# A change to a kernel

A Trainium2 kernel in raw Bass. Each change is traced through the code before it is run; then its result is given, and at the end why.

## The inputs

The reference program's inputs, by name, type and shape:

~~~text
L0_attn_x: float32 [8, 512, 256]
L0_attn_sf_w: float32 [256, 256]
L0_attn_sf_b: float32 [256]
L0_attn_mask: float32 [256, 256]
L0_attn_wq: float32 [256, 256]
L0_attn_bq: float32 [256]
L0_attn_wk: float32 [256, 256]
L0_attn_bk: float32 [256]
L0_attn_wv: float32 [256, 256]
L0_attn_bv: float32 [256]
L0_attn_wo: float32 [256, 256]
L0_attn_bo: float32 [256]
L0_attn_ff1_w: float32 [1024, 256]
L0_attn_ff1_b: float32 [1024]
L0_attn_ff2_w: float32 [256, 1024]
L0_attn_ff2_b: float32 [256]
L0_attn_g1: float32 [256]
L0_attn_b1: float32 [256]
L0_attn_g2: float32 [256]
L0_attn_b2: float32 [256]
L0_attn_g3: float32 [256]
L0_attn_b3: float32 [256]
L0_ffn_centroids: float32 [8, 256]
L0_ffn_ln_g: float32 [8, 256]
L0_ffn_ln_b: float32 [8, 256]
L0_ffn_w1: float32 [8, 1024, 256]
L0_ffn_b1: float32 [8, 1024]
L0_ffn_w2: float32 [8, 256, 1024]
L0_ffn_b2: float32 [8, 256]
~~~

## The kernel

This version passes the check below. Parts that the changes do not touch are left out, as marked.

~~~python
from contextlib import ExitStack
import concourse.bass as bass
from concourse import mybir
ALU = mybir.AluOpType
ACT = mybir.ActivationFunctionType
AX = mybir.AxisListType
F32 = mybir.dt.float32
BF16 = mybir.dt.bfloat16
I32 = mybir.dt.int32
U32 = mybir.dt.uint32
P = 128
NB, S, H = 8, 512, 256
NT = S // P
KD = H // P
NH, D = 16, 16
FF = 4 * H
FM = FF // P
NG = 4
GPAIRS = NH // 8
STEPS = 9
NE = 8
N_TOK = NB * S
QT = P // 4
NQ = P // QT
PART_ROWS = (slice(0, 2 * QT), slice(2 * QT, 3 * QT), slice(3 * QT, P))
NP = len(PART_ROWS)
PART_OF = (0, 0, 1, 2)
N_SLOT = (N_TOK + NE * (P - 1)) // P
XW = H + 4
EPS = 1e-5
UN, WN, XN, EN = 3, 4, 6, 4
N_CUT = 5
N_EARLY = -(-(N_CUT * S - NE * (P - 1)) // P)
N_FULL = -(-(N_TOK - NE * (P - 1)) // P)
N_MIX = -(-((N_TOK + NE * (QT - 1)) // QT - NQ * N_FULL) // NQ)
N_TILE = N_FULL + N_MIX
N_LATE = N_TILE - N_EARLY
MIXED = {N_EARLY + i: (i + 1) * N_MIX // N_LATE for i in range(N_LATE) if (i + 2) * N_MIX // N_LATE > (i + 1) * N_MIX // N_LATE}
FULL = {j: j - sum(i < j for i in MIXED) for j in range(N_TILE) if j not in MIXED}
assert list(MIXED.values()) == list(range(N_MIX)) and NE <= (NQ - 2) * N_MIX
N_TAB = (N_EARLY, N_FULL - N_EARLY, N_MIX, 2 * N_MIX)
UNIT = (P, P, 2 * QT, QT)
N_MOST = max(N_TAB)
assert N_MOST <= N_SLOT
C_G1, C_B1, C_G2, C_B2, C_G3, C_B3, C_BQ, C_BK, C_F1B, C_ME, C_MO = 0, 2, 4, 6, 8, 10, 12, 14, 16, 24, 25
NCOL = 26
C_DESC = 2 * P + S
NCON = C_DESC + 2 * NT * NE + NT
SLC_LE = NE * 32
SLC_J = SLC_LE + NE * NE + N_SLOT * NE
E_G, E_B, E_B1, E_B2 = 0, 2, 4, 12
EW = 12 + H
KT = P // 2
NKT = S // KT
PIECES = (((0, 0, 0),), ((0, 1, 64), (0, 7, 0)), ((0, 6, 0), (0, 2, 128)), ((0, 5, 0), (0, 3, 192)),
          ((0, 4, 0), (1, 4, 256)),
          ((1, 0, 0),), ((1, 1, 64), (1, 7, 0)), ((1, 6, 0), (1, 2, 128)), ((1, 5, 0), (1, 3, 192)))
MASKED = ((KT, 0), (2 * KT, 5 * KT), (3 * KT, 3 * KT), (4 * KT, 0), (KT, 0))
N_MASK, TRIANGLES = 7, (0, 3, 5, 6)
WEIGHED = ((0, (0,)), (1, (0, 1)), (2, (0, 1)), (3, (0, 1)), (4, (0,)), (4, (1,)), (5, (0,)), (6, (0, 1)), (7, (0, 1)),
           (8, (0, 1)))
AVS = len(WEIGHED)
FIRST, LAST = (0, 5), (4, 9)
VISITS = {3: (0, 1, 2), 5: (3, 4), 7: (5, 6, 7)}
VISITS0 = {2: (0,), 3: (1,), 4: (2,), 5: (3, 4), 7: (5, 6), 8: (7,)}
BUFFERS0, BUFFERS = (0, 1, 2, 3, 0, 1, 2, 3, 0), (0, 1, 2, 0, 1, 2, 0, 1, 0)
UNITS = ((0,), (1, 2), (3, 4), (5,), (6, 7), (8, 9), (10, 11), (12,), (13,))
UNITS1 = ((), (0, 1, 2)) + UNITS[2:]
N_ARENA = 16320
N_RING = KD * FF
LANE = 16
NORMS = ("ln1", "ln2", "ln3", "ln4")
class Count:
    def __init__(self):
        self.n = 0
    def up(self):
        self.n += 1
        return self.n
def build(nc, x, sfw, sfm, wq, wk, wv, wo, ff1, ff2, cent, rows, cols, consts, slotc, w1, w2, epack, out):
    xs_dram = nc.dram_tensor("token_store", (N_TOK + P, XW), F32, kind="Internal").ap()
    table = nc.dram_tensor("slot_table", ((NE + 1) * N_TOK * LANE, 1), I32, kind="Internal").ap()
    with ExitStack() as ctx:
        def sb(name, shape, dt=F32):
            return ctx.enter_context(nc.sbuf_tensor(name, shape, dt))
        def sem(name):
            return ctx.enter_context(nc.semaphore(name))
        ps = ctx.enter_context(nc.psum_tensor("ps", [P, 8, 512], F32))
        w2_sb = sb("w2_sb", [P, NE * FM * H])
        wts = sb("wts", [P, 4 * KD * H])
        arena = sb("arena", [P, N_ARENA])
        w1_ring = [wts[:, :]] + [arena[:, u * N_RING:(u + 1) * N_RING] for u in range(WN - 1)]
        con = sb("con", [P, NCON])
        nhalf = sb("nhalf", [P, NT])
        eps4 = sb("eps4", [P, NT])
        spare = sb("spare", [P, 4])
        s_w1 = [sem(f"s_w1{u}") for u in range(WN + 2)]
        s_w2, s_xstore, s_pad, s_tab = sem("s_w2"), sem("s_xstore"), sem("s_pad"), sem("s_tab")
        s_scat = [sem(f"s_scat{t}") for t in range(NT)]
        ident = con[:, 0:P]
        tri_u = con[:, P:2 * P]
        causal = con[:, 2 * P:2 * P + S]
        desc8 = con[:, C_DESC:C_DESC + NT * NE].rearrange("p (t e) -> p t e", t=NT)
        ebase = con[:, C_DESC + NT * NE:C_DESC + NT * NE + NE]
        tok0 = con[:, NCON - NT:NCON]
        sfT, wqT, wkT, wvT = (wts[:, i * KD * H:(i + 1) * KD * H].rearrange("p (k h) -> p k h", k=KD) for i in range(4))
        slc = con[0:1, P:P + 32 + NE * NE + N_SLOT]
        k128, jj = slc[:, 0:32], slc[:, 32 + NE * NE:]
        le = slc[:, 32:32 + NE * NE].rearrange("p (e f) -> p e f", e=NE)
        tmp = con[0:1, P + 256:P + 256 + NE * 32]
        wv_heads = wvT.rearrange("p k (h g d) -> p k h g d", g=2, d=D)
        woT = sb("woT", [P, KD, H])
        ff1T = sb("ff1T", [P, KD, FF])
        ff2T = sb("ff2T", [P, FM, H])
        centT = sb("centT", [P, KD, 32])
        affT = sb("affT", [P, NT, 32])
        col = sb("col", [P, NCOL])
        bkm = sb("bkm", [P, KD, 2])
        triu_b = sb("triu_b", [P, P], BF16)
        ones_b = sb("ones_b", [P, P], BF16)
        bvp = sb("bvp", [P, NH // 2, D])
        padid = sb("padid", [P, (NE + 1) * N_TOK // P], I32)
        parts, at = {}, 0
        for name, size in (("kT", KD * 2 * S), ("att", 2 * 4 * S), ("xin", NT * H), ("x1", NT * H), ("rowb", 4 * H),
                           ("qT", KD * S), ("mask", N_MASK * KT), ("vA", NT * NH * 32), ("nT", 2 * S), ("nD", S),
                           ("ctxT", KD * S), ("xkf", NT * H)):
            parts[name] = arena[:, at:at + size]
            at += size
        assert at == N_ARENA and KD * 2 * S + 2 * 4 * S == 3 * N_RING
        xin, xkf, x1 = (parts[n].rearrange("p (t h) -> p t h", h=H) for n in ("xin", "xkf", "x1"))
        mask = parts["mask"]
        rowb = parts["rowb"].rearrange("p (k h) -> p k h", k=4)
        qT = parts["qT"].rearrange("p (k s) -> p k s", k=KD)
        kT = parts["kT"].rearrange("p (k t g c) -> p k t g c", k=KD, t=NKT, g=2)
        vA = parts["vA"].rearrange("p (t h c) -> p t h c", t=NKT, h=NH // 2)
        att = parts["att"].rearrange("p (b f s) -> p b f s", b=2, f=4)
        nT = parts["nT"].rearrange("p (g q c) -> p g q c", g=2, c=32)
        nD = parts["nD"].rearrange("p (q c) -> p q c", c=32)
        ctxT = parts["ctxT"].rearrange("p (k s) -> p k s", k=KD)
        qT1 = w2_sb[:, (NE - 2) * FM * H:(NE - 2) * FM * H + KD * S].rearrange("p (k s) -> p k s", k=KD)
        kT1 = w2_sb[:, (NE - 1) * FM * H:].rearrange("p (k t g c) -> p k t g c", k=KD, t=NKT, g=2)
        avg = att[:, 0, 0, 0:P]
        b1b = att[:, 0, 1, 0:KD * P].rearrange("p (k q) -> p k q", k=KD)
        warm = att[:, 1, 0, :]
        x3x2 = sb("x3x2", [P, KD * S + NT * H])
        xT3 = x3x2[:, 0:KD * S].rearrange("p (k s) -> p k s", k=KD)
        x2 = x3x2[:, KD * S:].rearrange("p (t h) -> p t h", t=NT)
        den = sb("den", [P, 2, S // 32])
        rden = sb("rden", [P, 2, S // 32])
        r2xhT = sb("r2xhT", [P, 2 * NT * H + KD * S])
        r2 = r2xhT[:, 0:NT * H].rearrange("p (t h) -> p t h", t=NT)
        xhT = r2xhT[:, NT * H:]
        xh = xhT[:, 0:NT * H].rearrange("p (t h) -> p t h", t=NT)
        xT = xhT[:, NT * H:].rearrange("p (k s) -> p k s", k=KD)
        hT = sb("hT", [P, FM, S])
        w1_ring += [hT[:, u * FM // 2:(u + 1) * FM // 2, :].rearrange("p f s -> p (f s)") for u in range(2)]
        w2_copy = [ff1T[:, :, :].rearrange("p k f -> p (k f)"), ff2T[:, :, :].rearrange("p f h -> p (f h)"), x3x2[:, :],
                   r2xhT[:, 0:2 * NT * H]]
        hrow = xT[:, :, :].rearrange("p k s -> p (k s)")
        sfM = hT[:, 0, :].rearrange("p (k h) -> p k h", k=KD)
        sfG = hT[:, 1, :].rearrange("p (k h) -> p k h", k=KD)
        zrow = hT[:, 2, 0:XW]
        x4 = sb("x4", [P, NT, XW])
        x4T = xT
        xT0 = xT
        ohf = sb("ohf", [P, NT, NE])
        amax2 = sb("amax2", [P, NT])
        oh = sb("oh", [P, NT + 2, NE], BF16)
        base = sb("base", [P, NE])
        posf = sb("posf", [P, NT, NE])
        pos1 = sb("pos1", [P, NT])
        posi = sb("posi", [P, NT], U32)
        tokf = sb("tokf", [P, NT])
        toki = sb("toki", [P, NT], I32)
        cnt, full, til, end, beg, upto, ntaken, wh = (
            sb(n, [1, NE]) for n in ("cnt", "full", "til", "end", "beg", "upto", "ntaken", "wh"))
        extra, nhalves = sb("extra", [1, NE]), sb("nhalves", [1, NE])
        ind, onh = (sb(n, [1, N_MOST, NE]) for n in ("ind", "onh"))
        tabf = sb("tabf", [1, 3, N_MOST])
        over = sb("over", [1, N_MOST])
        tabs = [sb(f"tab{k}", [1, 3 * n], I32) for k, n in enumerate(N_TAB)]
# ... lines 181 to 185 left out
        def weights(b, n):
            u = (BUFFERS if b else BUFFERS0)[n]
            if u < 2:
                return att[:, u, :, :]
            return xhT[:, :].rearrange("p (f s) -> p f s", f=4) if b else hT[:, 4 * u - 8:4 * u - 4, :]
        def released(n):
            return 1 + max(w for w, (k, _) in enumerate(WEIGHED) if k == n)
        def wait_weights(eng, b, n):
            buffers = BUFFERS if b else BUFFERS0
            had = [k for k in range(n) if buffers[k] == buffers[n]]
            if had:
                eng.wait_ge(s_av, AVS * b + released(had[-1]))
            elif b:
                eng.wait_ge(s_av, AVS * b)
            if n == 2 and b == 0:
                eng.wait_ge(s_pad, 16)
            if n == 2 and b:
                eng.wait_ge(s_T["ln3"], 2 * b)
                eng.wait_ge(s_v, 2 * b + 2)
                eng.wait_ge(s_k, 2 * b + 2)
                if b > 1:
                    eng.wait_ge(s_af, b - 1)
        s_load_s, s_load, s_load_a, s_load_f = sem("s_load_s"), sem("s_load"), sem("s_load_a"), sem("s_load_f")
        s_load_c, s_load_i, s_load_r = sem("s_load_c"), sem("s_load_i"), sem("s_load_r")
        s_slc = sem("s_slc")
        s_x = sem("s_x")
        s_warm, s_fill, s_const, s_sfg, s_sfc, s_copied, s_pa0, s_mask = (
            sem(f"s_{n}") for n in ("warm", "fill", "const", "sfg", "sfc", "copied", "pa0", "mask"))
        s_pa, s_pb, s_xb2, s_r2 = sem("s_pa"), sem("s_pb"), sem("s_xb2"), sem("s_r2")
        s_var = {w: sem(f"s_var_{w}") for w in NORMS}
        s_eps = {w: sem(f"s_eps_{w}") for w in NORMS}
        s_rs = {w: sem(f"s_rs_{w}") for w in NORMS}
        s_nm0, s_nm = sem("s_nm0"), sem("s_nm")
        s_xh = {w: sem(f"s_xh_{w}") for w in NORMS}
        s_T = {w: sem(f"s_T_{w}") for w in NORMS}
        s_Te = {w: sem(f"s_Te_{w}") for w in NORMS}
        s_Td = {w: sem(f"s_Td_{w}") for w in NORMS}
        s_xT, s_xTe, s_sf, s_x1 = sem("s_xT"), sem("s_xTe"), sem("s_sf"), sem("s_x1")
        s_q, s_k, s_v = sem("s_q"), sem("s_k"), sem("s_v")
        s_qe, s_ke, s_ve = sem("s_qe"), sem("s_ke"), sem("s_ve")
        s_s, s_sd, s_sa, s_av = sem("s_s"), sem("s_sd"), sem("s_sa"), sem("s_av")
        s_nT = sem("s_nT")
        s_cT, s_wo, s_x2 = sem("s_cT"), sem("s_wo"), sem("s_x2")
        s_f1, s_f1e = sem("s_f1"), sem("s_f1e")
        s_f2, s_r3 = sem("s_f2"), sem("s_r3")
        s_af, s_oh, s_rk, s_pos = sem("s_af"), sem("s_oh"), sem("s_rk"), sem("s_pos")
        h_T, h_Te = sem("h_T"), sem("h_Te")
        s_dve = sem("s_dve")
        def row(k):
            return rowb[:, k, :].unsqueeze(1).broadcast_to([P, NT, H])
        def halves(bank):
            return ps[:, bank, :].rearrange("p (t h) -> p t h", t=2)
        def quarter(bank, t):
            return ps[:, bank + t // 2, (t % 2) * H:(t % 2) * H + H]
        ids = sb("ids", [P, N_TILE], I32)
        R = range(UN)
        def ring(at, size, count):
            return [arena[:, at + u * size:at + (u + 1) * size] for u in range(count)]
        at = 3 * N_RING
        ep = ring(at, EW + 12 * (NP - 1), EN)
        at += EN * (EW + 12 * (NP - 1))
        xg = ring(at, XW, 4)
        at += 4 * XW
        sxh = ring(at, H, 2)
        at += 2 * H
        sxT = ring(at, KD * P, 1)
        assert at + KD * P <= 3 * N_RING + 2 * NT * H + 4 * H
        at = 3 * N_RING + 2 * NT * H + 4 * H
        sxT += ring(at, KD * P, 2)
        sxh += ring(at + 2 * KD * P, H, 1)
        at += 2 * KD * P + H
        xx = ring(at, H, UN)
        at += UN * H
        xg += ring(at, XW, 2)
        at += 2 * XW
        hTs = ring(at, FM * P, UN)
        at += UN * FM * P
        rr = ring(at, H, UN)
        at += UN * H
        oo = ring(at, H, UN)
        assert at + UN * H <= N_ARENA
        sxT = [v.rearrange("p (k s) -> p k s", k=KD) for v in sxT]
        shT = [v.rearrange("p (f s) -> p f s", f=FM) for v in hTs]
        ex = [sb(f"ex{u}", [P, 1]) for u in R]
        al = [sb(f"al{u}", [P, 1]) for u in R]
        sst = [[sb(f"est{k}{u}", [P, 6]) for u in R] for k in range(2)]
        smv = [[sb(f"emv{k}{u}", [P, 2]) for u in R] for k in range(2)]
        srs = [[sb(f"ers{k}{u}", [P, 1]) for u in R] for k in range(2)]
        d_ids = [sem(f"d_ids{u}") for u in range(XN)]
        d_ep = [sem(f"d_ep{u}") for u in range(EN)]
        d_xg = [sem(f"d_xg{u}") for u in range(XN)]
        d_out = [sem(f"d_out{u}") for u in R]
        m_ha, m_hb, m_Ta, m_Tb, m_add, m_add2, m_w2 = (sem(f"m_{n}") for n in ("ha", "hb", "Ta", "Tb", "add", "add2", "w2"))
        w1_of, before, turn_w1, queue, used = {}, {}, {}, list(range(WN)), {}
        for j in range(N_TILE):
            if j == 2 * WN:
                queue = [WN, WN + 1] + queue
            w1_of[j] = [queue.pop(0) for _ in range(NP if j in MIXED else 1)]
            queue += w1_of[j]
            before[j] = [used[u][-1] if u in used else -1 for u in w1_of[j]]
            for u in w1_of[j]:
                used.setdefault(u, []).append(j)
            turn_w1[j] = [16 * len(used[u]) for u in w1_of[j]]
        p_ex, p_xx, p_e1, p_al = (sem(f"p_{n}") for n in ("ex", "xx", "e1", "al"))
        p_var, p_eps, p_rs, p_st = ([sem(f"p_{n}{k}") for k in range(2)] for n in ("var", "eps", "rs", "st"))
        p_xh, p_xT, p_xTe, p_l1a, p_l1d = (sem(f"p_{n}") for n in ("xh", "xT", "xTe", "l1a", "l1d"))
        p_hTa, p_hTd, p_l2, p_y, p_pre, p_o = (sem(f"p_{n}") for n in ("hTa", "hTd", "l2", "y", "pre", "o"))
        def turn(j, ring=UN):
            return 16 * (j // ring + 1)
        def turn_of(j, ring, parts):
            return 16 * sum(parts if i in MIXED else 1 for i in range(j % ring, j + 1, ring))
        def quarter_rows(q):
            return slice(q * QT, (q + 1) * QT)
        def columns_of(part):
            return EW + 12 * (part - 1) if part else 0
        def pe_keep_warm(eng, bank, count):
            for _ in range(count):
                eng.matmul(ps[:, bank, :].rearrange("p (c q) -> p c q", c=4), ident,
                           ident.unsqueeze(1).broadcast_to([P, 4, P]), start=True, stop=True)
        def pe_transposes(eng, src, banks, done):
            for kd in range(KD):
                for t in range(NT):
                    last = eng.transpose(ps[:, banks[kd], t * P:(t + 1) * P], src[:, t, kd * P:(kd + 1) * P], ident)
                last.then_inc(done, 1)
# ... lines 310 to 324 left out
        def pe_x_T(eng, b, kd, bank):
            eng.wait_ge(s_x, 16 * (b + 1))
            if b:
                eng.wait_ge(s_r3, 2 * (b - 2) + 1)
            if b and kd:
                eng.wait_ge(s_xTe, 2 * b + 1)
            for t in range(NT):
                last = eng.transpose(ps[:, bank, t * P:(t + 1) * P], xin[:, t, kd * P:(kd + 1) * P], ident)
            last.then_inc(s_xT, 1)
# ... lines 334 to 343 left out
        def pe_ln2_T(eng, b, bank=0):
            for i in range(2):
                eng.wait_ge(s_xh["ln2"], 2 * b + i + 1)
                for kd in range(KD):
                    for t in (2 * i, 2 * i + 1):
                        last = eng.transpose(ps[:, bank + kd, t * P:(t + 1) * P], xh[:, t, kd * P:(kd + 1) * P], ident)
                    if i:
                        last.then_inc(s_T["ln2"], 1)
# ... lines 352 to 369 left out
        def pe_ahead_x_T(eng):
            eng.wait_ge(s_x, 2 * 16)
            for kd in range(KD):
                for t in range(NT):
                    last = eng.transpose(ps[:, 6 + kd, t * P:(t + 1) * P], xin[:, t, kd * P:(kd + 1) * P], ident)
                last.then_inc(s_xT, 1)
        def pe_ahead_head(eng, w, m, bank, done):
            for kd in range(KD):
                last = eng.matmul(ps[:, bank, :], w[:, kd, m * P:(m + 1) * P], xT[:, kd, :], start=kd == 0, stop=kd == KD - 1)
            last.then_inc(done, 1)
# ... lines 380 to 451 left out
        def pe_proj_o(eng, b):
            eng.wait_ge(s_cT, 2 * b + 2)
            for t in range(NT):
                for kd in range(KD):
                    last = eng.matmul(quarter(4, t), ctxT[:, kd, t * P:(t + 1) * P], woT[:, kd, :], start=kd == 0,
                                      stop=kd == KD - 1)
                if t % 2:
                    last.then_inc(s_wo, 1)
        def pe_ln3_T(eng, b):
            eng.wait_ge(s_xh["ln3"], b + 1)
            if b:
                eng.wait_ge(s_r3, 2 * b)
            else:
                eng.wait_ge(s_qe, 4)
            pe_transposes(eng, xh, (6, 7), s_T["ln3"])
# ... lines 467 to 476 left out
        def pe_ffn2_part(eng, b, t, part):
            for m in part:
                last = eng.matmul(quarter(6, t), hT[:, m, t * P:(t + 1) * P], ff2T[:, m, :], start=m == 0,
                                  stop=m == FM - 1)
            if t % 2 and FM - 1 in part:
                last.then_inc(s_f2, 1)
        def pe_ffn2(eng, b, t, half):
            if t == 0 and half == 0:
                eng.wait_ge(s_f1e, FM * b + FM)
            pe_ffn2_part(eng, b, t, range(4 * half, 4 * half + 4))
        def pe_unit(eng, f, k):
            if k < FM:
                pe_ffn1(eng, f, k)
            else:
                pe_ffn2(eng, f, (k - FM) // 2, k % 2)
        def pe_ln4_T(eng, g):
            eng.wait_ge(s_xh["ln4"], g + 1)
            pe_transposes(eng, x4, (4, 5), s_T["ln4"])
        def pe_affinity_tiles(eng, bank):
            for kd in range(KD):
                for s in range(4):
                    last = eng.matmul(ps[32 * s:32 * s + 32, bank, 0:P].rearrange("p (t i) -> p t i", t=NT), centT[:, kd, :],
                                      x4T[:, kd, :].rearrange("p (t q i) -> p t q i", t=NT, q=4)[:, :, s, :],
                                      start=kd == 0, stop=kd == KD - 1, skip_group_check=True)
            return last
        def pe_affinity(eng, g):
            eng.wait_ge(s_Te["ln4"], g + 1)
            eng.wait_ge(s_Td["ln4"], g + 1)
            pe_affinity_tiles(eng, 5).then_inc(s_af, 1)
# ... lines 506 to 516 left out
        def pe_late_affinity(eng):
            eng.wait_ge(h_Te, 2)
            pe_affinity_tiles(eng, 7).then_inc(s_af, 1)
        def pe_rank(eng, g, bank=5):
            eng.wait_ge(s_oh, g + 1)
            def sums(t):
                return ps[:, bank, P + t * NE:P + (NT + 1) * NE]
            def chosen(t):
                return oh[:, t:t + NT + 1, :].rearrange("p t e -> p (t e)")
# ... lines 526 to 530 left out
        def slot_pe_x_T(eng, j):
            u = j % UN
            eng.wait_ge(p_xh, j + 1)
            if j:
                eng.wait_ge(p_xTe, j)
            for kd in range(KD):
                last = eng.transpose(ps[:, 6, kd * P:(kd + 1) * P], sxh[u][:, kd * P:(kd + 1) * P], ident)
            last.then_inc(p_xT, 1)
# ... lines 539 to 569 left out
        def slot_pe_between(eng, then):
            if then < N_TILE:
                slot_pe_x_T(eng, then)
            if then - 1 in MIXED:
                mixed_pe_turn(eng, then - 1)
        def mixed_pe_layer1(eng, j):
            u, b0 = j % UN, 2 * (j % 2)
            for p in range(NP):
                eng.wait_ge(s_w1[w1_of[j][p]], turn_w1[j][p])
            eng.wait_ge(p_xTe, j + 1)
# ... lines 580 to 588 left out
        def mixed_pe_turn(eng, j):
            b0, i = 2 * (j % 2), MIXED[j]
            for k, (ready, done) in enumerate(((m_ha, m_Ta), (m_hb, m_Tb))):
                eng.wait_ge(ready, i + 1)
                for f in range(4):
                    last = eng.transpose(ps[:, b0 + k, f * P:(f + 1) * P], hrow[:, (4 * k + f) * P:(4 * k + f + 1) * P], ident)
                last.then_inc(done, 1)
        def mixed_pe_layer2(eng, j, then):
# ... lines 597 to 599 left out
            eng.wait_ge(p_y, j - 1)
            eng.wait_ge(m_w2, NP * (MIXED[j] + 1))
            for f in range(FM):
                if f == 4:
                    slot_pe_between(eng, then)
                for q in range(NQ):
                    w = w2_copy[(NP * MIXED[j] + PART_OF[q]) % len(w2_copy)]
                    last = eng.matmul(ps[quarter_rows(q), 4 + j % 2, 0:H], shT[u][:, f, quarter_rows(q)],
                                      w[:, f * H:(f + 1) * H], start=f == 0, stop=f == FM - 1, skip_group_check=True)
            last.then_inc(p_l2, 1)
        def slot_pe_weights(eng, j):
            if j == N_EARLY:
                eng.wait_ge(s_tab, 2)
            return slot_entry(eng, j, 0, (NE - 1) * FM * H)
# ... lines 614 to 720 left out
        def dve_row_stats(eng, w, src, half):
            for t in (2 * half, 2 * half + 1):
                last = eng.bn_stats(stats[w][:, t, :], src[:, t, 0:H])
            return last
        def dve_mean_var(eng, w, last):
            last.then_inc(s_dve, 1)
            eng.wait_ge(s_dve, dve.up())
            for t in range(NT):
                last = eng.bn_aggr(mv[w][:, t, :], stats[w][:, t, :])
            last.then_inc(s_var[w], 1)
        def dve_normalise(eng, b, w, src, dst):
            eng.wait_ge(s_rs[w], b + 1)
            for t in range(NT):
                last = eng.tensor_scalar(dst[:, t, 0:H], src[:, t, 0:H], mv[w][:, t, 0:1], rstd[w][:, t:t + 1],
                                         ALU.subtract, ALU.mult)
            last.then_inc(s_xh[w], 1)
        def dve_ln1_stats(eng, b):
            eng.wait_ge(s_x, 16 * (b + 1))
            dve_row_stats(eng, "ln1", xin, 0)
            dve_mean_var(eng, "ln1", dve_row_stats(eng, "ln1", xin, 1))
        def dve_first_constants(eng):
            eng.wait_ge(s_fill, 1)
            eng.wait_ge(s_load_c, 16)
            eng.tensor_copy(triu_b[:, :], tri_u)
            eng.tensor_copy(tokf[:, :], tok0).then_inc(s_pos, 1)
            for kd in range(KD):
                eng.tensor_tensor(bkm[:, kd, :], col[:, C_ME:C_ME + 2], col[:, C_BK + kd:C_BK + kd + 1].broadcast_to([P, 2]),
                                  ALU.mult)
            eng.tensor_copy(base[:, :], ebase).then_inc(s_copied, 1)
# ... lines 750 to 784 left out
        def dve_ln2(eng, b):
            if b >= 2:
                eng.wait_ge(s_T["ln3"], 2 * b - 2)
            for i in range(2):
                eng.wait_ge(s_rs["ln2"], 2 * b + i + 1)
                for t in (2 * i, 2 * i + 1):
                    last = eng.tensor_scalar(xh[:, t, :], x1[:, t, :], mv["ln2"][:, t, 0:1], rstd["ln2"][:, t:t + 1],
                                             ALU.subtract, ALU.mult)
                last.then_inc(s_xh["ln2"], 1)
        def dve_ln2_T(eng, b, bank=0):
            eng.wait_ge(s_T["ln2"], 2 * b + 2)
            eng.wait_ge(s_sf, 2 * b + 2)
            eng.tensor_scalar(xT[:, 1, :], ps[:, bank + 1, :], col[:, C_G2 + 1:C_G2 + 2], col[:, C_B2 + 1:C_B2 + 2], ALU.mult,
                              ALU.add).then_inc(s_Td["ln2"], 1)
# ... lines 799 to 809 left out
        def masked(b, n):
            return 3 * (n + 1) if b == 0 else 3 * STEPS + STEPS * (b - 1) + n + 1
        def score_views(b, n, banks):
            w = MASKED[n % 5][0]
            dst, src = weights(b, n)[:, banks, :], ps[:, banks, :]
            if n == 4:
                o, i = (v.rearrange("p s (c q) -> p (s c) q", c=2) for v in (dst, src))
                return (o[:, :, 0:w], i[:, :, 0:w]), (o[:, :, w:], i[:, :, w:])
            return (dst[:, :, 0:w], src[:, :, 0:w]), (dst[:, :, w:], src[:, :, w:])
        def dve_mask(eng, b, n, banks):
            o, i = score_views(b, n, banks)[0]
            w, at = MASKED[n % 5]
            eng.scalar_tensor_tensor(out=o, in0=i, scalar=0.0, in1=mask[:, at:at + w].unsqueeze(1).broadcast_to([P, i.shape[1], w]),
                                     op0=ALU.max, op1=ALU.mult).then_inc(s_sd, 1)
        def dve_first_scores(eng, n):
            if n == 0:
                eng.wait_ge(s_mask, 1)
            eng.wait_ge(s_s, n + 1)
            wait_weights(eng, 0, n)
            dve_mask(eng, 0, n, slice(0, 2))
            dve_mask(eng, 0, n, slice(2, 4))
            o, i = score_views(0, n, slice(3, 4))[1]
            eng.tensor_scalar(o, i, 0.0, None, ALU.max).then_inc(s_sd, 1)
        def act_first_scores(eng, n):
            wait_weights(eng, 0, n)
            for k, banks in enumerate((slice(0, 2), slice(2, 3))):
                eng.wait_ge(s_sd, 3 * n + k + 1)
                o, i = score_views(0, n, banks)[1]
                last = eng.activation(o, i, ACT.Relu)
            last.then_inc(s_sa, 1)
        def dve_scores(eng, b, n):
            eng.wait_ge(s_s, STEPS * b + n + 1)
            wait_weights(eng, b, n)
            dve_mask(eng, b, n, slice(0, 4))
        def dve_turn_out(eng, b, grp):
            eng.wait_ge(s_av, AVS * b + LAST[grp // 2] + 1)
            eng.transpose(nT[:, grp % 2, :, :].rearrange("p q c -> p (q c)"), ps[:, 4 + grp % 2, :]).then_inc(s_nT, 1)
# ... lines 847 to 860 left out
        def dve_add_o(eng, b):
            eng.wait_ge(s_xb2, b + 1)
            for i in range(2):
                eng.wait_ge(s_wo, 2 * b + i + 1)
                v = x2[:, 2 * i:2 * i + 2, :]
                eng.tensor_tensor(v, halves(4 + i), v, ALU.add).then_inc(s_x2, 1)
                eng.wait_ge(s_x2, 2 * b + i + 1)
                last = dve_row_stats(eng, "ln3", x2, i)
            return last
        def dve_ln3(eng, b):
            if b < NB - 1:
                eng.wait_ge(s_T["ln2"], 2 * b + 4)
            dve_normalise(eng, b, "ln3", x2, xh)
        def dve_ln3_T(eng, b):
            eng.wait_ge(s_T["ln3"], 2 * b + 2)
            if b:
                eng.wait_ge(s_f1, FM * b)
            eng.tensor_scalar(xT3[:, 1, :], ps[:, 7, :], col[:, C_G3 + 1:C_G3 + 2], col[:, C_B3 + 1:C_B3 + 2], ALU.mult,
                              ALU.add).then_inc(s_Td["ln3"], 1)
        def dve_add_ffn(eng, b, i):
            eng.wait_ge(s_f2, 2 * b + i + 1)
            eng.wait_ge(s_r2, b + 1)
            v = r2[:, 2 * i:2 * i + 2, :]
            eng.tensor_tensor(v, halves(6 + i), v, ALU.add).then_inc(s_r3, 1)
            eng.wait_ge(s_r3, 2 * b + i + 1)
            return dve_row_stats(eng, "ln4", r2, i)
        def dve_ln4_T(eng, g):
            eng.wait_ge(s_T["ln4"], 2 * g + 2)
            eng.tensor_copy(x4T[:, 1, :], ps[:, 5, :]).then_inc(s_Td["ln4"], 1)
# ... lines 890 to 1002 left out
            def expert(v):
                return v[:, :].unsqueeze(1).broadcast_to([1, n, NE])
# ... lines 1005 to 1033 left out
        def slot_dve_stats(eng, j, k, src):
            u = j % UN
            eng.bn_stats(sst[k][u][:, :], src).then_inc(p_st[k], 1)
            eng.wait_ge(p_st[k], j + 1)
            eng.bn_aggr(smv[k][u][:, :], sst[k][u][:, :]).then_inc(p_var[k], 1)
        def slot_dve_in_stats(eng, j):
            eng.wait_ge(d_xg[j % XN], turn(j, XN))
            slot_dve_stats(eng, j, 0, xg[j % XN][:, 0:H])
        def slot_dve_in_norm(eng, j):
            u = j % UN
            eng.wait_ge(p_rs[0], j + 1)
            if j == 2:
                eng.wait_ge(s_s, STEPS * NB)
            if j >= UN:
                eng.wait_ge(p_xT, j - UN + 1)
            eng.tensor_scalar(sxh[u], xg[j % XN][:, 0:H], smv[0][u][:, 0:1], srs[0][u][:, :], ALU.subtract,
                              ALU.mult).then_inc(p_xh, 1)
        def slot_dve_alpha(eng, j):
            u = j % UN
            eng.wait_ge(p_ex, j + 1)
            eng.tensor_scalar(al[u][:, :], ex[u][:, :], 1.0, None, ALU.add).then_inc(p_e1, 1)
            eng.wait_ge(p_e1, j + 1)
            eng.reciprocal(al[u][:, :], al[u][:, :]).then_inc(p_al, 1)
        def slot_dve_hidden(eng, j):
            u = j % UN
            eng.wait_ge(p_l1d, j + 1)
            eng.wait_ge(d_ep[j % EN], turn_of(j, EN, 2 * NP))
            if j < UN:
                eng.wait_ge(s_av, AVS * NB)
# ... lines 1063 to 1065 left out
            for f in range(4, FM):
                last = eng.tensor_scalar(shT[u][:, f, :], ps[:, 2 * (j % 2) + 1, (f - 4) * P:(f - 3) * P],
                                         ep[j % EN][:, E_B1 + f:E_B1 + f + 1], 0.0, ALU.add, ALU.max)
            last.then_inc(p_hTd, 1)
        def slot_dve_bias(eng, j):
            u = j % UN
            if j == 0:
                eng.wait_ge(s_wo, 2 * NB)
                eng.wait_ge(s_r2, NB)
            eng.wait_ge(d_ep[j % EN], turn_of(j, EN, 2 * NP))
            eng.wait_ge(p_xx, j + 1)
            eng.wait_ge(p_al, j + 1)
            eng.scalar_tensor_tensor(out=rr[u], in0=ep[j % EN][:, E_B2:E_B2 + H], scalar=al[u][:, :], in1=xx[u], op0=ALU.mult,
                                     op1=ALU.add).then_inc(p_pre, 1)
        def slot_dve_out_stats(eng, j):
            u = j % UN
            eng.wait_ge(p_l2, j + 1)
            eng.wait_ge(p_pre, j + 1)
            eng.scalar_tensor_tensor(out=rr[u], in0=ps[:, 4 + j % 2, 0:H], scalar=al[u][:, :], in1=rr[u], op0=ALU.mult,
                                     op1=ALU.add).then_inc(p_y, 1)
            eng.wait_ge(p_y, j + 1)
            slot_dve_stats(eng, j, 1, rr[u])
        def slot_dve_out_norm(eng, j):
            u = j % UN
            eng.wait_ge(p_rs[1], j + 1)
            if j >= UN:
                eng.wait_ge(d_out[u], turn(j - UN))
            eng.tensor_scalar(oo[u], rr[u], smv[1][u][:, 0:1], srs[1][u][:, :], ALU.subtract, ALU.mult).then_inc(p_o, 1)
        def mixed_dve_rows(eng, j):
            i = MIXED[j]
            eng.wait_ge(p_l1d, j + 1)
            if i:
                eng.wait_ge(m_Tb, i)
            else:
                eng.wait_ge(s_af, NB)
            eng.tensor_copy(hrow[:, S:2 * S], ps[:, 2 * (j % 2) + 1, :]).then_inc(m_hb, 1)
        def mixed_dve_hidden(eng, j):
            u, i, c = j % UN, MIXED[j], ep[j % EN]
            eng.wait_ge(d_ep[j % EN], turn_of(j, EN, 2 * NP))
            eng.wait_ge(p_l2, j - UN + 1)
            quarters = c[:, EW:EW + 12 * (NP - 1)].rearrange("p (q e) -> p e q", q=NP - 1)
            for k, (turned, done) in enumerate(((m_Ta, m_add), (m_Tb, m_add2))):
                eng.wait_ge(turned, i + 1)
# ... lines 1109 to 1113 left out
                eng.tensor_tensor(shT[u][:, f, 2 * QT:P].rearrange("p f (q c) -> p f q c", c=QT),
                                  src[:, :, 2 * QT:P].rearrange("p f (q c) -> p f q c", c=QT),
                                  quarters[:, e, :].unsqueeze(3).broadcast_to([P, 4, NP - 1, QT]), ALU.add).then_inc(done, 1)
            eng.wait_ge(m_add2, i + 1)
            eng.tensor_scalar(shT[u][:, 4:FM, :], shT[u][:, 4:FM, :], 0.0, None, ALU.max).then_inc(p_hTd, 1)
# ... lines 1119 to 1252 left out
        def act_ln2_T(eng, b, bank=0):
            eng.wait_ge(s_T["ln2"], 2 * b + 1)
            eng.wait_ge(s_sf, 2 * b + 2)
            eng.activation(xT[:, 0, :], ps[:, bank, :], ACT.Identity, bias=col[:, C_B2:C_B2 + 1],
                           scale=col[:, C_G2:C_G2 + 1]).then_inc(s_Te["ln2"], 1)
# ... lines 1258 to 1266 left out
        def act_keys(eng, b, heads=range(KD), banks=(4, 5)):
            for m in heads:
                eng.wait_ge(s_k, 2 * b + m + 1)
                for par, c in ((0, C_ME), (1, C_MO)):
                    last = eng.activation((kT1 if b == 1 else kT)[:, m, :, par, :],
                                          ps[:, banks[m], :].rearrange("p (t c) -> p t c", c=KT), ACT.Identity,
                                          bias=bkm[:, m, par:par + 1], scale=col[:, c:c + 1])
                last.then_inc(s_ke, 1)
        def act_ln3_T(eng, b):
            eng.wait_ge(s_T["ln3"], 2 * b + 1)
            if b:
                eng.wait_ge(s_f1, FM * b)
            eng.activation(xT3[:, 0, :], ps[:, 6, :], ACT.Identity, bias=col[:, C_B3:C_B3 + 1],
                           scale=col[:, C_G3:C_G3 + 1]).then_inc(s_Te["ln3"], 1)
        def act_ffn1(eng, b, m):
            eng.wait_ge(s_f1, FM * b + m + 1)
            if m == 0:
                eng.wait_ge(s_f2, 2 * b) if b else eng.wait_ge(s_av, AVS)
            eng.activation(hT[:, m, :], ps[:, 6 + m % 2, :], ACT.Relu,
                           bias=col[:, C_F1B + m:C_F1B + m + 1]).then_inc(s_f1e, 1)
        def act_scores(eng, b, n):
            eng.wait_ge(s_sd, masked(b, n))
            wait_weights(eng, b, n)
            o, i = score_views(b, n, slice(0, 4))[1]
            eng.activation(o, i, ACT.Relu).then_inc(s_sa, 1)
# ... lines 1292 to 1300 left out
        def act_values_bias(eng):
            eng.wait_ge(s_load_r, 16)
            pairs = rowb[:, 3, :].rearrange("p (h g d) -> p h g d", g=2, d=D)
            for g in range(2):
                r = slice(g * KT, (g + 1) * KT)
                last = eng.activation(bvp[r, :, :], pairs[r, :, g, :], ACT.Copy)
            last.then_inc(s_mask, 1)
# ... lines 1308 to 1316 left out
        def act_ln4_T(eng, g):
            eng.wait_ge(s_T["ln4"], 2 * g + 1)
            eng.activation(x4T[:, 0, :], ps[:, 4, :], ACT.Copy).then_inc(s_Te["ln4"], 1)
        def act_late_T(eng, h):
            eng.wait_ge(h_T, h + 1)
            if h == 0:
                eng.wait_ge(s_af, NB - 1)
            eng.activation(x4T[:, :, 2 * h * P:(2 * h + 2) * P], ps[:, 7, :].rearrange("p (k s) -> p k s", k=KD),
                           ACT.Copy).then_inc(h_Te, 1)
        def slot_act_norm(eng, j):
            u = j % UN
            eng.wait_ge(d_xg[j % XN], turn(j, XN))
            if j == 0:
                eng.wait_ge(s_av, AVS * NB)
            if j >= UN:
                eng.wait_ge(p_al, j - UN + 1)
            eng.activation(ex[u][:, :], xg[j % XN][:, H:H + 1], ACT.Exp, scale=-1.0).then_inc(p_ex, 1)
            if j >= UN:
                eng.wait_ge(p_pre, j - UN + 1)
            eng.activation(xx[u], xg[j % XN][:, 0:H], ACT.Copy, scale=2.0).then_inc(p_xx, 1)
        def slot_act_x_T(eng, j):
            u, c = j % UN, ep[j % EN]
            eng.wait_ge(p_xT, j + 1)
            eng.wait_ge(d_ep[j % EN], turn_of(j, EN, 2 * NP))
            if j < UN:
                eng.wait_ge(s_xb2, NB)
# ... lines 1343 to 1352 left out
        def slot_act_hidden(eng, j):
            u = j % UN
            eng.wait_ge(p_l1a, j + 1)
            if j < UN:
                eng.wait_ge(s_av, AVS * NB)
                eng.wait_ge(s_wo, 2 * NB)
            else:
                eng.wait_ge(p_l2, j - UN + 1)
            for f in range(4):
                last = eng.activation(shT[u][:, f, :], ps[:, 2 * (j % 2), f * P:(f + 1) * P], ACT.Relu,
                                      bias=ep[j % EN][:, E_B1 + f:E_B1 + f + 1])
            last.then_inc(p_hTa, 1)
        def mixed_act_rows(eng, j):
            i = MIXED[j]
            eng.wait_ge(p_l1a, j + 1)
            if i:
                eng.wait_ge(m_Ta, i)
            else:
                eng.wait_ge(s_af, NB)
            eng.activation(hrow[:, 0:S], ps[:, 2 * (j % 2), :], ACT.Copy).then_inc(m_ha, 1)
        def mixed_act_hidden(eng, j):
            u = j % UN
            eng.wait_ge(m_add, MIXED[j] + 1)
            eng.activation(shT[u][:, 0:4, :], shT[u][:, 0:4, :], ACT.Relu).then_inc(p_hTa, 1)
        def mixed_act_weights(eng, n):
            slots = list(MIXED)
            i, p = n // NP, n % NP
            if n == 0:
                eng.wait_ge(s_tab, len(N_TAB))
# ... lines 1382 to 1387 left out
            else:
                eng.wait_ge(p_l2, slots[(n - len(w2_copy)) // NP] + 1)
            at = part_entry(eng, slots[i], p, 0, (NE - 1) * FM * H)
            eng.activation(w2_copy[n % len(w2_copy)], w2_sb[:, bass.ds(at, FM * H)], ACT.Copy).then_inc(m_w2, 1)
# ... lines 1392 to 1430 left out
        def act_program(eng):
# ... lines 1432 to 1457 left out
            for j in range(2, N_TILE):
# ... lines 1459 to 1464 left out
                if j in MIXED:
                    mixed_act_weights(eng, NP * MIXED[j] + 1)
                elif j == N_EARLY or j - 1 in MIXED and MIXED[j - 1] + 1 < N_MIX:
                    mixed_act_weights(eng, NP * (MIXED[j - 1] + 1) if j - 1 in MIXED else 0)
                if j + 1 < N_TILE:
                    slot_act_x_T(eng, j + 1)
# ... lines 1471 to 1474 left out
                if j in MIXED:
                    mixed_act_weights(eng, NP * MIXED[j] + 2)
                if j == 2:
                    act_ln4(eng, f)
                if j == 3:
                    act_late_T(eng, 1)
        def pool_rstd(eng, b, w):
            eng.wait_ge(s_var[w], b + 1)
            eng.tensor_tensor(rstd[w][:, :], mv[w][:, :, 1], eps4[:, 0:NT], ALU.add).then_inc(s_eps[w], 1)
            eng.wait_ge(s_eps[w], b + 1)
            eng.tensor_tensor(rstd[w][:, :], rstd[w][:, :], nhalf[:, 0:NT], ALU.pow).then_inc(s_rs[w], 1)
        def pool_rstd_ln2(eng, b):
            for i in range(2):
                v = rstd["ln2"][:, 2 * i:2 * i + 2]
                eng.wait_ge(s_var["ln2"], 2 * b + i + 1)
                eng.tensor_tensor(v, mv["ln2"][:, 2 * i:2 * i + 2, 1], eps4[:, 0:2], ALU.add).then_inc(s_eps["ln2"], 1)
                eng.wait_ge(s_eps["ln2"], 2 * b + i + 1)
                eng.tensor_tensor(v, v, nhalf[:, 0:2], ALU.pow).then_inc(s_rs["ln2"], 1)
        def pool_shift4(eng, g):
            eng.wait_ge(s_rs["ln4"], g + 1)
            eng.tensor_tensor(nmean[:, :], mv["ln4"][:, :, 0], rstd["ln4"][:, :], ALU.mult).then_inc(s_nm0, 1)
            eng.wait_ge(s_nm0, g + 1)
            eng.tensor_tensor(nmean[:, :], nmean[:, :], neg1[:, :], ALU.mult).then_inc(s_nm, 1)
        def pool_pre_a(eng, b):
            eng.wait_ge(s_x, 16 * (b + 1))
            eng.wait_ge(s_xh["ln2"], 2 * b)
            eng.tensor_tensor(x1[:, :, :], xin[:, :, :], row(0), ALU.add).then_inc(s_pa, 1)
        def pool_pre_b(eng, b):
            if b:
                eng.wait_ge(s_r2, b)
            else:
                eng.wait_ge(s_load_r, 16)
            eng.tensor_tensor(xkf[:, :, :], xin[:, :, :], row(2), ALU.add).then_inc(s_pb, 1)
        def pool_pre2(eng, b):
            eng.wait_ge(s_x1, 2 * b + 2)
            if b:
                eng.wait_ge(s_xh["ln3"], b)
                eng.wait_ge(s_r2, b)
            eng.tensor_tensor(x2[:, :, :], x1[:, :, :], row(1), ALU.add).then_inc(s_xb2, 1)
        def pool_scatter_ids(eng, g):
            for t in range(NT):
                eng.wait_ge(s_scat[t], 16 * (g + 1))
            eng.wait_ge(s_pos, g + 2)
            eng.tensor_tensor(spare[:, 3:4], spare[:, 2:3], spare[:, 2:3], ALU.add)
            for t in range(NT):
                eng.indirect_dma_start(out=table, out_offset=bass.IndirectOffsetOnAxis(ap=posi[:, t:t + 1], axis=0),
                                       in_=toki[:, t:t + 1], in_offset=None).then_inc(s_scat[t], 16)
        def pool_residual2(eng, b):
            eng.wait_ge(s_x2, 2 * b + 2)
            if b:
                eng.wait_ge(s_xh["ln4"], b)
            else:
                eng.wait_ge(s_xh["ln3"], 1)
            eng.tensor_tensor(r2[:, :, :], xkf[:, :, :], x2[:, :, :], ALU.add).then_inc(s_r2, 1)
        def slot_pool_gather(eng, j):
            u = j % XN
            eng.wait_ge(d_ids[u], turn_of(j, XN, NP))
            if j == 0:
                eng.wait_ge(s_pad, 16)
# ... lines 1534 to 1540 left out
            if j == N_EARLY:
                eng.wait_ge(s_xstore, 16 * NB)
            if j >= XN:
                eng.wait_ge(p_xh, j - XN + 1)
                eng.wait_ge(p_xx, j - XN + 1)
            rows_of = xs_dram[0:N_CUT * S, :] if j < N_EARLY else xs_dram
            eng.indirect_dma_start(out=xg[u], out_offset=None, in_=rows_of,
                                   in_offset=bass.IndirectOffsetOnAxis(ap=ids[:, j:j + 1], axis=0)).then_inc(d_xg[u], 16)
        def slot_pool_rstd(eng, j, k):
            u = j % UN
            eng.wait_ge(p_var[k], j + 1)
            eng.tensor_tensor(srs[k][u][:, :], smv[k][u][:, 1:2], eps4[:, 0:1], ALU.add).then_inc(p_eps[k], 1)
            eng.wait_ge(p_eps[k], j + 1)
            eng.tensor_tensor(srs[k][u][:, :], srs[k][u][:, :], nhalf[:, 0:1], ALU.pow).then_inc(p_rs[k], 1)
        def slot_pool_scatter(eng, j):
            u = j % UN
            eng.wait_ge(p_o, j + 1)
            eng.indirect_dma_start(out=out, out_offset=bass.IndirectOffsetOnAxis(ap=ids[:, j:j + 1], axis=0),
                                   in_=oo[u], in_offset=None, bounds_check=N_TOK - 1,
                                   oob_is_err=False).then_inc(d_out[u], 16)
        def pool_empty_lists(eng):
            c, w = (NE + 1) * N_TOK // P, LANE // NT
            for t in range(NT):
                eng.dma_start(table.rearrange("(p c) o -> p (c o)", p=P)[:, t * w * c:(t + 1) * w * c].rearrange(
                    "p (w c) -> p w c", w=w), padid[:, :].unsqueeze(1).broadcast_to([P, w, c])).then_inc(s_scat[t], 16)
# ... lines 1566 to 1630 left out
        def sp_load_x(eng, b):
            if b:
                eng.wait_ge(s_pa, b - 1) if b > 1 else eng.wait_ge(s_pa0, 1)
                eng.wait_ge(s_pb, b)
                eng.wait_ge(s_var["ln1"], b)
                eng.wait_ge(s_xT, 2 * b)
            eng.dma_start(xin[:, :, :], x[b * S:(b + 1) * S, :].rearrange("(t p) h -> p t h", p=P)).then_inc(s_x, 16)
        def sp_store_x(eng, g):
            eng.wait_ge(s_oh, g + 1)
            eng.dma_start(xs_dram[g * S:(g + 1) * S, :].rearrange("(t p) c -> p t c", p=P),
                          x4[:, :, :]).then_inc(s_xstore, 16)
        def slot_entry(eng, j, field, most):
            k, i = (0, j) if j < N_EARLY else (1, FULL[j] - N_EARLY)
            return eng.value_load(tabs[k][0:1, field * N_TAB[k] + i:field * N_TAB[k] + i + 1], min_val=0, max_val=most)
        def part_entry(eng, j, p, field, most):
            k, i = (3, 2 * MIXED[j] + p - 1) if p else (2, MIXED[j])
            i += field * N_TAB[k]
            return eng.value_load(tabs[k][0:1, i:i + 1], min_val=0, max_val=most)
        def slot_sp_ids(eng, j):
            if j >= XN:
                eng.wait_ge(d_xg[j % XN], turn(j - XN, XN))
            places = table.rearrange("(r l) o -> r (l o)", l=LANE)
            if j not in MIXED:
                at = slot_entry(eng, j, 1, NE * N_TOK)
                eng.dma_start(ids[:, j:j + 1], places[bass.ds(at, P), 0:1],
                              allow_slow_non_contiguous=True).then_inc(d_ids[j % XN], 16)
                return
            if MIXED[j] == 0:
                eng.wait_ge(s_tab, len(N_TAB))
            for p, rows in enumerate(PART_ROWS):
                at = part_entry(eng, j, p, 1, NE * N_TOK)
                eng.dma_start(ids[rows, j:j + 1], places[bass.ds(at, rows.stop - rows.start), 0:1],
                              allow_slow_non_contiguous=True).then_inc(d_ids[j % XN], 16)
        def slot_sp_rows(eng, j):
            if j in MIXED:
                return [part_entry(eng, j, p, 2, (NE - 1) * P) for p in range(NP)]
            return [slot_entry(eng, j, 2, (NE - 1) * P)]
        def slot_sp_ep(eng, j, at):
            if j >= EN:
                eng.wait_ge(p_y, j - EN + 1)
                eng.wait_ge(p_hTa, j - EN + 1)
                eng.wait_ge(p_hTd, j - EN + 1)
            if j not in MIXED:
                eng.dma_start(ep[j % EN][:, 0:EW], epack[bass.ds(at[0], P), :]).then_inc(d_ep[j % EN], 16)
                return
            for p, rows in enumerate(PART_ROWS):
                c = columns_of(p)
                eng.dma_start(ep[j % EN][:, c:c + 12], epack[bass.ds(at[p], P), 0:12],
                              allow_slow_non_contiguous=True).then_inc(d_ep[j % EN], 16)
                eng.dma_start(ep[j % EN][rows, E_B2:E_B2 + H],
                              epack[bass.ds(at[p], rows.stop - rows.start), E_B2:E_B2 + H]).then_inc(d_ep[j % EN], 16)
        def slot_sp_w1(eng, j, at):
            if j == 0:
                eng.wait_ge(s_v, 2 * NB)
            elif j == 1:
                eng.wait_ge(s_s, STEPS * NB)
            elif j < WN:
                eng.wait_ge(s_av, AVS * NB)
            for p, u in enumerate(w1_of[j]):
                if before[j][p] >= 0:
                    eng.wait_ge(p_l1d, before[j][p] + 1)
                elif u >= WN:
                    eng.wait_ge(s_f2, 2 * NB)
                eng.dma_start(w1_ring[u], w1[bass.ds(at[p], P), :]).then_inc(s_w1[u], 16)
        def sp_program(eng):
            sp_load_x(eng, 0)
            eng.dma_start(ident, consts[:, 0:P]).then_inc(s_load_i, 16)
            eng.dma_start(rowb[:, 0, :], rows[:, 0, :]).then_inc(s_load, 16)
            eng.dma_start(con[:, P:NCON], consts[:, P:NCON]).then_inc(s_load_c, 16)
            eng.dma_start(rowb[:, 1:4, :], rows[:, 1:4, :]).then_inc(s_load_r, 16)
            for d, src in ((wqT[:, :, :], wq), (wkT[:, :, :], wk), (wvT[:, :, :], wv), (woT[:, :, :], wo)):
                eng.dma_start(d, src).then_inc(s_load_a, 16)
            for d, src in ((ff1T[:, :, :], ff1), (ff2T[:, :, :], ff2), (centT[:, :, 0:NE], cent)):
                eng.dma_start(d, src).then_inc(s_load_f, 16)
            eng.wait_ge(s_fill, 1)
            eng.dma_start(xs_dram[N_TOK:N_TOK + P, :], zrow).then_inc(s_pad, 16)
            eng.wait_ge(s_copied, 1)
            eng.wait_ge(s_mask, 1)
            for d, src in ((k128, slotc[:, 0:32]), (slc[:, 32:32 + NE * NE], slotc[:, SLC_LE:SLC_LE + NE * NE]),
                           (jj, slotc[:, SLC_J:SLC_J + N_SLOT])):
                eng.dma_start(d, src).then_inc(s_slc, 16)
            for b in range(NB):
                if b < NB - 1:
                    if b >= 2:
                        sp_store_x(eng, b - 2)
                    sp_load_x(eng, b + 1)
                    eng.wait_ge(s_x, 16 * (b + 2))
                if b == NE - 2:
                    eng.wait_ge(s_s, 2 * STEPS)
                eng.dma_start(w2_sb[:, b * FM * H:(b + 1) * FM * H], w2[b * P:(b + 1) * P, :]).then_inc(s_w2, 16)
                if b == NB - 1:
                    for t in range(NT):
                        eng.wait_ge(s_scat[t], 16 * (N_CUT + 1))
                    eng.wait_ge(s_tab, 1)
                    for j in range(XN):
                        slot_sp_ids(eng, j)
                    slot_sp_w1(eng, 0, slot_sp_rows(eng, 0))
                    eng.wait_ge(s_pb, NB)
                    eng.wait_ge(s_xb2, NB)
                    eng.wait_ge(s_xT, 2 * NB)
                    for j in range(EN):
                        slot_sp_ep(eng, j, slot_sp_rows(eng, j))
            sp_store_x(eng, NB - 3)
            slot_sp_ids(eng, XN)
            for j in range(1, WN):
                slot_sp_w1(eng, j, slot_sp_rows(eng, j))
            sp_store_x(eng, NB - 2)
            for j in range(WN, N_TILE):
                if j == 8:
                    sp_store_x(eng, NB - 1)
                if j + 3 == N_EARLY:
                    for t in range(NT):
                        eng.wait_ge(s_scat[t], 16 * (NB + 1))
                    eng.wait_ge(s_tab, 2)
                at = slot_sp_rows(eng, j)
                slot_sp_ep(eng, j, at)
                slot_sp_w1(eng, j, at)
                if XN <= j + 3 < N_TILE:
                    slot_sp_ids(eng, j + 3)
        with nc.Block() as block:
            block.sync(sp_program)
            block.gpsimd(pool_program)
            block.scalar(act_program)
            block.tensor(pe_program)
            block.vector(dve_program)
def kernel(**inputs):
    import numpy as np
    import concourse.bacc as bacc
    from concourse.bass_utils import run_bass_kernel_spmd
    a = {k: np.asarray(v) for k, v in inputs.items()}
    def by_rows(w):
        return np.ascontiguousarray(w.T.reshape(-1, P, w.shape[0]).transpose(1, 0, 2))
    def column(v):
        return v.reshape(-1, P).T
    f32 = np.float32
    c = "L0_attn_"
    half = (np.arange(P) // D % 2)[:, None]
    scale = f32(D ** -0.5)
    cols = np.concatenate([column(a[c + n]) for n in ("g1", "b1", "g2", "b2", "g3", "b3", "bq", "bk", "ff1_b")]
                          + [(half == 0) * scale, (half == 1) * scale], axis=1).astype(f32)
    rows = np.stack([np.broadcast_to(a[c + n], (P, H)) for n in ("sf_b", "bo", "ff2_b", "bv")], axis=1)
    i = np.arange(P)
    e = np.arange(NE)
    consts = np.concatenate([
        np.eye(P), i[:, None] < i[None, :], i[:, None] <= np.arange(S)[None, :],
        np.broadcast_to(np.tile(NE - e, NT), (P, NT * NE)), np.broadcast_to(np.tile(e * N_TOK, NT), (P, NT * NE)),
        i[:, None] + P * np.arange(NT)[None, :]], axis=1).astype(f32)
    slotc = np.concatenate([np.tile(P * np.arange(32), NE), np.tril(np.ones((NE, NE))).ravel(),
                            np.repeat(np.arange(N_SLOT), NE), np.arange(N_SLOT)])[None, :].astype(f32)
    f = "L0_ffn_"
    w1 = np.concatenate([by_rows(w).reshape(P, -1) for w in a[f + "w1"]], axis=0)
    w2 = np.concatenate([by_rows(w).reshape(P, -1) for w in a[f + "w2"]], axis=0)
    epack = np.concatenate([np.concatenate([column(a[f + "ln_g"][k]), column(a[f + "ln_b"][k]),
                                            column(a[f + "b1"][k]), np.broadcast_to(a[f + "b2"][k], (P, H))], axis=1)
                            for k in range(NE)], axis=0)
    arrays = dict(x=a[c + "x"].reshape(N_TOK, H), sfw=by_rows(a[c + "sf_w"]), sfm=by_rows(a[c + "mask"]),
                  wq=by_rows(a[c + "wq"]), wk=by_rows(a[c + "wk"]), wv=by_rows(a[c + "wv"]), wo=by_rows(a[c + "wo"]),
                  ff1=by_rows(a[c + "ff1_w"]), ff2=by_rows(a[c + "ff2_w"]), cent=by_rows(a[f + "centroids"]),
                  rows=rows, cols=cols, consts=consts, slotc=slotc, w1=w1, w2=w2, epack=epack)
    nc = bacc.Bacc("TRN2", target_bir_lowering=False, num_devices=1)
    args, feed = [], {}
    for name, v in arrays.items():
        v = np.ascontiguousarray(v)
        feed[f"in_{name}"] = v
        args.append(nc.dram_tensor(f"in_{name}", v.shape, mybir.dt.from_np(v.dtype), kind="ExternalInput").ap())
    out = nc.dram_tensor("out_y", (N_TOK, H), F32, kind="ExternalOutput").ap()
# ... lines 1797 to 1800 left out
~~~

## The check

Each version is built for the chip and then run in the instruction-level simulator with its race detector on. The run must end, and the outputs must be finite and agree with the reference within bounds. A version can fail by a data race, a semaphore race, a deadlock, NaN or inf, wrong values, a read of memory that it has not written, or a refusal by the build. The simulator fills memory that was never written with NaN and refuses most reads of bytes that still belong to an earlier tile. The race detector takes semaphore waits and drains, with what follows from them, as order. Queue order serves between TensorE's matmuls and transposes, except in the row-tile case below; on another engine it does not order a compute instruction's write after an earlier compute instruction's read, whatever the distance. It also counts as data races, when nothing orders them, two engines on one PSUM bank and 32-partition quadrant, reads included; two matmuls from different row tiles of one tiling mode into one bank and quadrant; and two Pool instructions in which different Q7 cores both read or both write the same 16 partitions, the cores being counted from each operand's start partition. A wait on an engine's compute instruction covers its earlier compute instructions. Most reads of SBUF or PSUM bytes last written under another tensor's name are refused, padding included.

## Change 1, to the kernel above

~~~diff
--- before.py
+++ after.py
@@ -28,7 +28,7 @@
 N_SLOT = (N_TOK + NE * (P - 1)) // P
 XW = H + 4
 EPS = 1e-5
-UN, WN, XN, EN = 3, 4, 6, 4
+UN, WN, XN, EN = 3, 4, 6, 6
 N_CUT = 5
 N_EARLY = -(-(N_CUT * S - NE * (P - 1)) // P)
 N_FULL = -(-(N_TOK - NE * (P - 1)) // P)
@@ -118,6 +118,7 @@
         triu_b = sb("triu_b", [P, P], BF16)
         ones_b = sb("ones_b", [P, P], BF16)
         bvp = sb("bvp", [P, NH // 2, D])
+        ep_more = sb("ep_more", [P, 2, EW + 12 * (NP - 1)])
         padid = sb("padid", [P, (NE + 1) * N_TOK // P], I32)
         parts, at = {}, 0
         for name, size in (("kT", KD * 2 * S), ("att", 2 * 4 * S), ("xin", NT * H), ("x1", NT * H), ("rowb", 4 * H),
@@ -242,8 +243,8 @@
         def ring(at, size, count):
             return [arena[:, at + u * size:at + (u + 1) * size] for u in range(count)]
         at = 3 * N_RING
-        ep = ring(at, EW + 12 * (NP - 1), EN)
-        at += EN * (EW + 12 * (NP - 1))
+        ep = ring(at, EW + 12 * (NP - 1), EN - 2) + [ep_more[:, u, :] for u in range(2)]
+        at += (EN - 2) * (EW + 12 * (NP - 1))
         xg = ring(at, XW, 4)
         at += 4 * XW
         sxh = ring(at, H, 2)
@@ -1728,7 +1729,7 @@
                     eng.wait_ge(s_pb, NB)
                     eng.wait_ge(s_xb2, NB)
                     eng.wait_ge(s_xT, 2 * NB)
-                    for j in range(EN):
+                    for j in range(WN):
                         slot_sp_ep(eng, j, slot_sp_rows(eng, j))
             sp_store_x(eng, NB - 3)
             slot_sp_ids(eng, XN)
~~~

### Trace

1. Hunks, in order.
   - EN goes from 4 to 6. This touches the `ep` list, `d_ep` (two more semaphores), every `j % EN`, `turn_of(j, EN, 2 * NP)` and the `j >= EN` waits of `slot_sp_ep`.
   - New tensor `ep_more`, [128, 2, 292] F32.
   - `ep` becomes four arena buffers plus two views of `ep_more`; `at` advances by `(EN - 2) * 292`.
   - The prologue loop over `slot_sp_ep` becomes `range(WN)`.

2. Layout. N_RING = 2048, so `at` starts at 6144. Four buffers of 292 end at 7312, as before. `xg` then ends at 8352, `sxh` at 8864, and `sxT` at 9120, within the asserted 9216. EN - 2 = 4 equals the old EN, so no arena view moves.

3. Space. Growth is 2 * 292 * 4 = 2336 bytes. Large tensors: w2_sb 65536, wts 8192, arena 65280, con 3344, woT 2048, ff1T 8192, ff2T 8192, x3x2 8192, r2xhT 12288, hT 16384, x4 4160, giving 201808. Medium and small printed ones (centT, affT, col, bkm, triu_b, ones_b, bvp, padid, den, rden, routing tensors, ind/onh, tabs, ids, est/emv/ers) add about 6600. The omitted declarations at 181 to 185 cover names such as `stats`, `mv`, `rstd`; at their used shapes about 600. The old total is near 209008, the new near 211344. Rounding each small tensor up to 32 bytes adds about 900, giving about 212250. The Trainium skill's SBUF page leaves about 208 KiB = 212992 bytes. It fits narrowly; the unseen lines keep a small doubt. Printed semaphores count about 145 with the two new ones, below the 256 on the core, of which some are reserved.

4. Is every tile loaded exactly once? The prologue loads 0, 1, 2, 3. The main loop `for j in range(WN, N_TILE)` loads 4 to 33. With `range(EN)` tiles 4 and 5 would have gone twice; `range(WN)` avoids that.

5. Counts. N_EARLY = 13, N_FULL = 25, N_MIX = 9, N_TILE = 34. MIXED keys are 14, 16, 18, 21, 23, 25, 28, 30, 32. Tile 4: slot 4, one DMA, `turn_of` = 16. Tile 14: slot 2, range(2, 15, 6) = 2, 8, 14, so 16 * (1 + 1 + 6) = 128; increments are 16 + 16 + 96 = 128. Tile 33: slot 3, tiles 3, 9, 15, 21, 27, 33, only 21 mixed, 16 * 11 = 176, matching the DMAs. No consumer asks for more than arrives.

6. Do tiles 4 and 5 now load too early? `j >= EN` is false, so nothing is awaited. Their bytes are `ep_more`, which nothing else names, so there is neither an old reader nor a foreign writer. Tile 6 is the first reuse: it writes arena slot 0 after `p_y >= 1`, `p_hTa >= 1`, `p_hTd >= 1`.

7. Readers of a slot at reuse. `slot_dve_bias` reads E_B2 and is followed by the `p_y` increment on DVE. `slot_act_x_T` takes the columns before that tile's `slot_act_hidden` or `mixed_act_hidden` raises `p_hTa`; its exact instructions are partly left out. `slot_dve_hidden` and `mixed_dve_hidden` raise `p_hTd`. For tile 20 the waits are for 15, meaning tiles 0 to 14 are done, and slot 2 last held tile 14. The writes are ordered after the reads.

8. Can `d_ep` be met by other increments? Tile j's DMAs are issued only after tile j - 6 finished, and that tile had waited for its own full total. The six DMAs of a mixed tile share one semaphore, but every wait is for their sum. No intermediate value is used.

9. Were the old, tighter waits ordering something else on SP? They gave `p_y >= j - 3`, tiles up to j - 4. `slot_sp_w1` has its own `p_l1d >= before + 1` (tile 4: ring 0, value 1) and `s_f2` for rings 4 and 5. `slot_sp_ids` waits on `d_xg`, `sp_store_x` on `s_oh`. Table reads keep `s_tab` waits: 1 in the prologue, 2 at j = 10, 4 at `slot_sp_ids(14)` run in trip 11.

10. Did a consumer lean on them through `d_ep`? Three-deep buffers (`shT`, `rr`, `sxT`) need tile j - 3, which the old chain, reaching j - 4, did not supply. Printed guards of three-deep buffers include `p_l2 >= j - UN + 1` for `shT`, `p_xT` for `sxh` and `d_out` for `oo`; `al` is covered by DVE's own `p_y` wait. The PSUM banks of the two layers alternate by j % 2 and need tile j - 2, again beyond the old chain.

11. Written bytes. A full tile fills 0:268. A mixed tile fills 0:12, 268:280, 280:292 and E_B2 rows in three partition parts covering 0 to 127. `ep_more[:, u, :]` is [128, 292], so the slices and the "p (q e) -> p e q" rearrange work unchanged.

12. Deadlock. SP waits became weaker and its order is unchanged, so no cycle is added.

13. Weighing. No fault is found. The riskiest access is the DMA of tile 6 and later over a slot read six tiles earlier, closed by `eng.wait_ge(p_y, j - EN + 1)` with its two companions. Remaining doubt is the space total and omitted lines. The forecast is that it passes.

Verdict before the run: it passes the check (chance of passing: 88 in 100).

### Result

The version passed the check. It also gave the right result on a Trainium2 chip.

## Why change 1 passed

A near version failed with a data race:

~~~text
RaceCondition: Single-core race (core 0)
READ(ep_more) without proper synchronization with prior op WRITE(ep_more) that updates d_ep4 to 32, but this READ only waited on d_ep4 >= 16. The prior op is SDMA packets on HWDGE queue of SP (qSPDynamicHW) engines 0,1,2,3,4,5,6,7,8,9,10,11,12,13,14,15 (#55 on engine 0).
Prior Instruction I-400 :  SP DMACopy out=[dt.float32@ep_more_set:[[584, 128], [1, 268]], R64[SP_bcreg0_lo:SP_bcreg0_hi]] in=[dt.float32@in_epack_set:R[SP_tmp_398][[268, 128], [1, 268]], R64[SP_bcreg0_lo:SP_bcreg0_hi]] queue=qSPDynamicHW mode=Copy oob_is_err=True cce_op=AluOpType.bypass single_packet=False ant_dge_precooked=True  update:S[d_ep4]+=16
[cut]
~~~

From that version to this one:

~~~diff
--- before.py
+++ after.py
@@ -1730,5 +1730,5 @@
                     eng.wait_ge(s_xb2, NB)
                     eng.wait_ge(s_xT, 2 * NB)
-                    for j in range(EN):
+                    for j in range(WN):
                         slot_sp_ep(eng, j, slot_sp_rows(eng, j))
             sp_store_x(eng, NB - 3)
~~~

Raising `EN` to 6 separates two things that used to share the value 4: ring depth and number of tiles loaded in the prologue. The main loop `for j in range(WN, N_TILE)` starts at 4, so the prologue must stop there. `for j in range(WN):` does that, and each tile's pack is loaded once.

The near version kept `range(EN)`. Tiles 4 and 5 were then loaded in the prologue and again in the main loop. The second load met no wait, since `if j >= EN` is false for both. Tile 4's consumers wait for `turn_of(4, 6, 6)` = 16, which the first load already meets, while the second raises `d_ep4` to 32 and rewrites the same bytes of `ep_more`. That is the message: a write "that updates d_ep4 to 32", a read that "only waited on d_ep4 >= 16". The cut message does not name the reader; likely it is `slot_act_x_T` or a DVE reader of tile 4. In the unchanged kernel `EN` and `WN` are both 4, so `range(EN)` was harmless.

The deciding rule, in the message and the Trainium skill's DMA page, is that a wait on a DMA's semaphore orders that DMA's data for a reader only if it covers its full increment. From tile 6 on, reuse is held by the `p_y`, `p_hTa` and `p_hTd` waits with `j - EN + 1`.

The trace in hindsight. The forecast was right. Step 4 decided it: it found that `range(EN)` would load tiles 4 and 5 twice. Step 5 supplied the matching totals: 16 for tile 4, 128 for tile 14, 176 for tile 33, all confirmed on recount. Step 3 rested partly on the unprinted declarations (about 600 bytes) and on an assumed rounding; the result settles that the version fits. Step 7 rested on partly left-out bodies of `slot_act_x_T` and the hidden-layer helpers; the pass found no race there, and the chip run gave the right result. Step 13 named tile 6's reuse as the riskiest access, while the near version broke at slot 4, the first of the two added buffers, before any reuse; step 4 covers that.

To carry over. When a ring's depth constant is raised, check every loop bounded by it against the loop that continues the work, so that each tile is loaded once and the readers' semaphore totals count every load.
